# A change to a kernel

A Trainium2 kernel in raw Bass. Each change is traced through the code before it is run; then its result is given, and at the end why.

## The inputs

From the reference program:

~~~python
kernel_name = 'mk_conv_seq_d2_conv_nchw512_r2_a267be'
~~~

The reference program's inputs, by name, type and shape:

~~~text
x: float32 [8, 256, 32, 32]
L0_conv_gamma: float32 [256]
L0_conv_beta: float32 [256]
L0_conv_w_qkv: float32 [768, 256]
L0_conv_b_qkv: float32 [768]
L0_conv_w_proj: float32 [256, 256]
L0_conv_b_proj: float32 [256]
L1_conv_gn_w: float32 [256]
L1_conv_gn_b: float32 [256]
L1_conv_qkv_w: float32 [768, 256]
L1_conv_proj_w: float32 [256, 256]
L1_conv_proj_b: float32 [256]
~~~

## The kernel

This version passes the check below.

~~~python
from contextlib import ExitStack
import numpy as np
import concourse.bass as bass
from concourse import mybir
F32 = mybir.dt.float32
F32R = mybir.dt.float32r
ALU = mybir.AluOpType
ACT = mybir.ActivationFunctionType
AX = mybir.AxisListType
LAYERS, B, C, S = 2, 8, 256, 1024
HEADS, GROUPS = 8, 32
EPS = 1e-5
HD = C // HEADS
SCALE = float(HD) ** -0.5
P = 128
CT = C // P
HG = HEADS // CT
NT = S // P
HALF = 512
NH = S // HALF
BLOCKS = LAYERS * B
SLOTS = BLOCKS * CT
UNITS = NH * NT * HG
KROWS = 3 * HD
MROW = KROWS
POOLED = 6
ADDS = POOLED - 1
QUARTERS = 2 * NH
STAGE_DMAS = 2 * 3
MAX_BANKS = 3
MAX_GROUP = HG * NH
PV_AT = 3
SUMS_AT = 5
MAX_FROM, MAX_TO = 4, 62
FIRST_AT = (9, 14, 19, 24)
QK_AT = (34, 41, 48, 55)
STEP = 2
GN_AT = 22
LOOP_FROM, LOOP_SLOTS = 1, 4
LOOPS = (SLOTS - 4) // LOOP_SLOTS
class Slot:
    def __init__(self, n, j, phase):
        self.n, self.j = n, j
        self.g = phase % 2
        self.qk = phase % 2
        self.v = (phase // 2) % 2
        self.phase = phase
def plain(n):
    return Slot(n, n // 2, n % 4)
def looped(i, k):
    return Slot(LOOP_SLOTS * i + LOOP_FROM + k, 2 * i + (LOOP_FROM + k) // 2, (LOOP_FROM + k) % 4)
def run_slots(eng, slot):
    slot(plain(0), first=True)
    with eng.Fori(0, LOOPS) as i:
        for k in range(LOOP_SLOTS):
            slot(looped(i, k))
    for n in range(LOOP_FROM + LOOPS * LOOP_SLOTS, SLOTS):
        slot(plain(n), has_next=n + 1 < SLOTS, has_second=n + 2 < SLOTS)
def max_units_at(u):
    if not MAX_FROM <= u < MAX_TO:
        return range(0)
    span = MAX_TO - MAX_FROM
    return range((u - MAX_FROM) * UNITS // span, (u - MAX_FROM + 1) * UNITS // span)
MAX_ROWS_AT = {}
for _e in range(NT):
    _u = next(u for u in range(UNITS) if (_e + 1) * MAX_GROUP - 1 in max_units_at(u))
    MAX_ROWS_AT[min(_u + 2, UNITS - 1)] = _e
def attention_layers(nc, x, w_qkv, w_proj, pars, bias_v, bias_proj, ident_in, group_in, out):
    nc.disable_value_cache = True
    ctx = ExitStack()
    with ctx:
        def sb(name, shape, dt=F32):
            return ctx.enter_context(nc.sbuf_tensor(name, shape, dt))
        def bank(name):
            return ctx.enter_context(nc.psum_tensor(name, [P, HALF], F32))
        def sem(name):
            return ctx.enter_context(nc.semaphore(name))
        between = nc.dram_tensor("between", [B, CT, P, S], F32).ap()
        wq = sb("wq", [P, CT, 3 * C])
        wp = sb("wp", [P, CT, C])
        bv = sb("bv", [P, HALF])
        par = sb("par", [P, 2, 8])
        bp = sb("bp", [P, CT])
        ident = sb("ident", [P, P])
        group = sb("group", [P, P])
        ones = sb("ones", [P, HD])
        eps = sb("eps", [P, CT])
        neg_half = sb("neg_half", [P, CT])
        xn = sb("xn", [P, CT, S])
        stats = sb("stats", [P, CT, NH, 6])
        mv = sb("mv", [P, CT, QUARTERS, 2])
        sq4 = sb("sq4", [P, CT, QUARTERS])
        inv_count = sb("inv_count", [P, CT, QUARTERS])
        sq = sb("sq", [P, CT])
        gm = sb("gm", [P, CT, 2])
        var = sb("var", [P, CT])
        rstd = sb("rstd", [P, CT])
        gn_a = sb("gn_a", [P, CT])
        gn_c = sb("gn_c", [P, CT])
        stage = {w: sb("stage_" + w, [P, S], F32R) for w in ("qh", "ql", "kh", "kl")}
        qs = [sb(f"qs{b}", [P, HG, S], F32R) for b in range(2)]
        ks = [sb(f"ks{b}", [P, HG, S], F32R) for b in range(2)]
        v = [sb(f"v{b}", [P, NT, C]) for b in range(2)]
        pt = [sb(f"pt{b}", [P, HG, HALF]) for b in range(4)]
        acc = sb("acc", [P, HG, HALF])
        raw_max = sb("raw_max", [P, 2, NT // NH, NH])
        neg_max = sb("neg_max", [P, 2, NT // NH])
        raw = sb("raw", [P, HALF])
        turned = sb("turned", [P, HALF])
        rden = sb("rden", [P, HALF // HD])
        att = sb("att", [P, CT, S])
        res = sb("res", [P, CT * NH, HALF])
        ps_t = [bank(f"ps_t{b}") for b in range(2)]
        ps_m = [bank(f"ps_m{b}") for b in range(MAX_BANKS)]
        ps_v = bank("ps_v")
        ps_d = bank("ps_d")
        ps_a = bank("ps_a")
        loaded = sem("constants_loaded")
        weights = sem("weights_loaded")
        wproj_loaded = sem("wproj_loaded")
        x_loaded = sem("x_loaded")
        res_loaded = sem("res_loaded")
        stored = sem("stored")
        staged = [sem(f"staged_head{h}") for h in range(HG)]
        const_dve = sem("const_dve")
        bn_done = sem("bn_done")
        mv_done = sem("mv_done")
        gm_ready = sem("gm_ready")
        gm_done = sem("gm_done")
        gn_step = sem("gn_step")
        xn_done = sem("xn_done")
        qk_ready = sem("qk_ready")
        qkh_done = sem("qkh_done")
        qkl_done = sem("qkl_done")
        v_ready = sem("v_ready")
        v_done = sem("v_done")
        proj_ready = sem("proj_ready")
        proj_done = sem("proj_done")
        sm_ready = sem("sm_ready")
        max_done = sem("max_done")
        neg_done = sem("neg_done")
        mrow_ready = sem("mrow_ready")
        mrow_done = sem("mrow_done")
        st_ready = sem("st_ready")
        exp_done = sem("exp_done")
        pv_done = sem("pv_done")
        pool_added = sem("pool_added")
        sum_ready = sem("sum_ready")
        raw_done = sem("raw_done")
        divide_step = sem("divide_step")
        norm_done = sem("norm_done")
        block = ctx.enter_context(nc.Block())
        @block.sync
        def _(sp):
            sp.dma_start(ident[:, :], ident_in).then_inc(loaded, 16)
            sp.dma_start(group[:, :], group_in).then_inc(loaded, 16)
            def load_block(layer, src, image, parity):
                for ct in range(CT):
                    sp.dma_start(xn[:, ct, :], src[image, ct]).then_inc(x_loaded, 16)
                sp.dma_start(par[:, parity, :], pars[layer]).then_inc(x_loaded, 16)
            def load_weights(layer):
                sp.dma_start(wq[:, :, :], w_qkv[layer]).then_inc(weights, 16)
                sp.dma_start(bv[:, :], bias_v[layer]).then_inc(weights, 16)
            def load_residual(layer, src, image):
                for ct in range(CT):
                    sp.dma_start(res[:, NH * ct:NH * ct + NH, :],
                                 src[image, ct].rearrange("p (h s) -> p h s", h=NH)).then_inc(res_loaded, 16)
                sp.dma_start(bp[:, :], bias_proj[layer]).then_inc(res_loaded, 16)
            def store_block(dst, j, image):
                for piece in range(CT * NH):
                    sp.wait_ge(proj_done, CT * NH * j + piece + 1)
                    h, ct = piece // CT, piece % CT
                    sp.dma_start(dst[image, ct][:, h * HALF:(h + 1) * HALF],
                                 res[:, NH * ct + h, :]).then_inc(stored, 16)
            def stage_slot(n, b):
                sp.wait_ge(qkl_done, 4 * n + 4)
                for h in range(HG):
                    for dst, parts in ((ks[b], ("kh", "kl", "kh")), (qs[b], ("qh", "qh", "ql"))):
                        for r, part in enumerate(parts):
                            sp.dma_start(dst[HD * r:HD * (r + 1), h, :].bitcast(F32),
                                         stage[part][HD * h:HD * (h + 1), :].bitcast(F32)).then_inc(staged[h], 16)
            load_weights(0)
            load_block(0, x, 0, 0)
            sp.dma_start(wp[:, :, :], w_proj[0]).then_inc(wproj_loaded, 16)
            stage_slot(0, 0)
            stage_slot(1, 1)
            sp.wait_ge(qk_ready, 8)
            load_block(0, x, 1, 1)
            def body(i, next_layer, done_layer):
                nsrc = x if next_layer == 0 else between
                dsrc, ddst = (x, between) if done_layer == 0 else (between, out)
                for k in range(LOOP_SLOTS):
                    s = looped(i, k)
                    sp.wait_ge(st_ready, UNITS * s.n)
                    stage_slot(s.n + 1, 1 - s.qk)
                    if s.g == 1:
                        continue
                    sp.wait_ge(qk_ready, 4 * (2 * s.j + 2))
                    if isinstance(i, int) and s.j == B - 1:
                        sp.wait_ge(v_done, 4 * B)
                        load_weights(1)
                        sp.wait_ge(weights, 64)
                    load_block(next_layer, nsrc, s.j + 1 - B * next_layer, 1 - s.v)
                    if not (isinstance(s.j, int) and s.j < 2):
                        sp.wait_ge(stored, 16 * CT * NH * (s.j - 1))
                    load_residual(done_layer, dsrc, s.j - 1 - B * done_layer)
                    store_block(ddst, s.j - 1, s.j - 1 - B * done_layer)
                    if isinstance(i, int) and s.j == B:
                        sp.dma_start(wp[:, :, :], w_proj[1]).then_inc(wproj_loaded, 16)
                        sp.wait_ge(wproj_loaded, 32)
            turn = B // 2 - 1
            body(0, 0, 0)
            with sp.Fori(1, turn) as i:
                body(i, 0, 0)
            body(turn, 1, 0)
            with sp.Fori(turn + 1, LOOPS) as i:
                body(i, 1, 1)
            for n in range(LOOP_FROM + LOOPS * LOOP_SLOTS, SLOTS):
                s = plain(n)
                if n + 1 < SLOTS:
                    sp.wait_ge(st_ready, UNITS * n)
                    stage_slot(n + 1, 1 - s.qk)
                if s.g == 0:
                    sp.wait_ge(stored, 16 * CT * NH * (s.j - 1))
                    load_residual(1, between, s.j - 1 - B)
                    store_block(out, s.j - 1, s.j - 1 - B)
            sp.wait_ge(stored, 16 * CT * NH * (BLOCKS - 1))
            load_residual(1, between, B - 1)
            store_block(out, BLOCKS - 1, B - 1)
            sp.wait_ge(stored, 16 * CT * NH * BLOCKS)
        @block.tensor
        def _(pe):
            def aux_free(mrows, sums, stats_done=None):
                if not (isinstance(mrows, int) and mrows == 0):
                    pe.wait_ge(mrow_done, mrows)
                if not (isinstance(sums, int) and sums == 0):
                    pe.wait_ge(norm_done, sums)
                if stats_done is not None:
                    pe.wait_ge(gm_done, stats_done)
            def scores_t(s, u):
                hf, t, h = u // (NT * HG), u // HG % NT, u % HG
                if not (isinstance(s.n, int) and UNITS * s.n + u < 2):
                    pe.wait_ge(exp_done, UNITS * s.n + u - 1)
                if t == 0:
                    pe.wait_ge(mrow_done, NT * s.n + NH * h + hf + 1)
                pe.matmul(ps_t[u % 2][:, :], ks[s.qk][0:KROWS + 1, h, t * P:(t + 1) * P],
                          qs[s.qk][0:KROWS + 1, h, hf * HALF:(hf + 1) * HALF],
                          start=True, stop=True).then_inc(st_ready, 1)
            def scores_for_max(n, b, w):
                h, t, kf = w // (NT * NH), w // NH % NT, w % NH
                if w % (NT * NH) == 0:
                    pe.wait_ge(staged[h], 16 * STAGE_DMAS * (n + 1))
                if w >= MAX_BANKS:
                    pe.wait_ge(max_done, UNITS * n + w - MAX_BANKS + 1)
                elif not (isinstance(n, int) and n == 0):
                    last = max(x for x in range(UNITS) if x % MAX_BANKS == w)
                    pe.wait_ge(max_done, UNITS * (n - 1) + last + 1)
                pe.matmul(ps_m[w % MAX_BANKS][:, :], qs[b][0:KROWS, h, t * P:(t + 1) * P],
                          ks[b][0:KROWS, h, kf * HALF:(kf + 1) * HALF],
                          start=True, stop=True).then_inc(sm_ready, 1)
            def max_rows(n, e, sums, stats_done=None):
                pe.wait_ge(neg_done, NT * n + e + 1)
                aux_free(NT * n + e, sums, stats_done)
                for t in range(NT // NH):
                    mm = pe.matmul(ps_a[MROW:MROW + 1, t * P:(t + 1) * P], neg_max[:, e % 2, t:t + 1],
                                   ident[:, :], start=True, stop=True)
                mm.then_inc(mrow_ready, 1)
            def weighted_values(s, hf, t):
                half = NH * s.n + hf
                pe.wait_ge(exp_done, HG * (NT * half + t + 1))
                if t == 0:
                    if not (isinstance(half, int) and half == 0):
                        pe.wait_ge(raw_done, half)
                    if hf == 0:
                        pe.wait_ge(v_done, 4 * s.j + 4)
                for h in range(HG):
                    c = (s.g * HG + h) * HD
                    mm = pe.matmul(ps_v[HD * h:HD * (h + 1), :], v[s.v][:, t, c:c + HD],
                                   pt[t % 4][:, h, :], start=(t == 0), stop=(t == NT - 1))
                mm.then_inc(pv_done, 1)
            def sums(s, hf, mrows):
                half = NH * s.n + hf
                pe.wait_ge(pool_added, ADDS * half + ADDS)
                aux_free(mrows, half)
                tiles = [pt[t % 4] for t in range(POOLED, NT)] + [acc]
                for k, tile in enumerate(tiles):
                    for h in range(HG):
                        mm = pe.matmul(ps_a[HD * h:HD * (h + 1), :], ones[:, :], tile[:, h, :],
                                       start=(k == 0), stop=(k == len(tiles) - 1))
                mm.then_inc(sum_ready, 1)
            def project_qk(g, r, kt):
                which, hf = r // NH, r % NH
                c = which * C + g * P
                mm = pe.matmul(ps_d[:, :], wq[:, kt, c:c + P], xn[:, kt, hf * HALF:(hf + 1) * HALF],
                               start=(kt == 0), stop=(kt == CT - 1))
                if kt == CT - 1:
                    mm.then_inc(qk_ready, 1)
            def project_v(r, t):
                for kt in range(CT):
                    mm = pe.matmul(ps_d[:, t * C:(t + 1) * C], xn[:, kt, (2 * r + t) * P:(2 * r + t + 1) * P],
                                   wq[:, kt, 2 * C:3 * C], start=(kt == 0), stop=(kt == CT - 1))
                if t == 1:
                    mm.then_inc(v_ready, 1)
            def project_out(piece, kt):
                hf, ct = piece // CT, piece % CT
                mm = pe.matmul(ps_d[:, :], wp[:, kt, ct * P:(ct + 1) * P],
                               att[:, kt, hf * HALF:(hf + 1) * HALF], start=(kt == 0), stop=(kt == CT - 1))
                if kt == CT - 1:
                    mm.then_inc(proj_ready, 1)
            def group_stats(j, mrows, nsums):
                pe.wait_ge(mv_done, MV_STEPS * (j + 1))
                aux_free(mrows, nsums)
                for quarter in range(QUARTERS):
                    mm = pe.matmul(ps_a[:, 0:2 * CT], group[:, :], mv[:, :, quarter, :],
                                   start=(quarter == 0), stop=(quarter == QUARTERS - 1))
                mm.then_inc(gm_ready, 1)
            def slot(s, first=False, has_next=True, has_second=True):
                prev = None if first else Slot(s.n - 1, s.j - (1 - s.g), (s.phase + 3) % 4)
                nsums = NH * s.n
                mrows = NT * (s.n + 1)
                stats_done = None
                for u in range(UNITS):
                    scores_t(s, u)
                    if u == SUMS_AT and not first:
                        sums(prev, NH - 1, mrows)
                    if u == SUMS_AT + UNITS // NH:
                        sums(s, 0, mrows_now(s, u) if has_next else mrows)
                        nsums = nsums + 1
                    if u % HG == PV_AT:
                        done = u // HG - 1
                        if done >= 0:
                            weighted_values(s, done // NT, done % NT)
                        elif not first:
                            weighted_values(prev, NH - 1, NT - 1)
                    if has_next:
                        for w in max_units_at(u):
                            scores_for_max(s.n + 1, 1 - s.qk, w)
                        if u in MAX_ROWS_AT:
                            max_rows(s.n + 1, MAX_ROWS_AT[u], nsums, stats_done)
                            stats_done = None
                    if s.g == 0 and has_second and u == GN_AT:
                        group_stats(s.j + 1, mrows_now(s, u, True), nsums)
                        stats_done = s.j + 2
                    if s.g == 0 and not first and u in FIRST_AT:
                        piece = FIRST_AT.index(u)
                        j = s.j - 1
                        if piece == 0:
                            pe.wait_ge(qkl_done, 4 * (s.n + 1) + 4)
                            pe.wait_ge(norm_done, NH * s.n)
                        else:
                            pe.wait_ge(proj_done, 4 * j + piece)
                        project_out(piece, 0)
                    if s.g == 0 and not first and u - STEP in FIRST_AT:
                        project_out(FIRST_AT.index(u - STEP), 1)
                    if s.g == 1 and has_second and u in FIRST_AT:
                        r = FIRST_AT.index(u)
                        if r == 0:
                            pe.wait_ge(qkl_done, 4 * (s.n + 1) + 4)
                        else:
                            pe.wait_ge(v_done, 4 * (s.j + 1) + r)
                        project_v(r, 0)
                    if s.g == 1 and has_second and u - STEP in FIRST_AT:
                        project_v(FIRST_AT.index(u - STEP), 1)
                    if has_second and u in QK_AT:
                        r = QK_AT.index(u)
                        if r == 0:
                            if s.g == 0:
                                pe.wait_ge(xn_done, CT * (s.j + 2))
                                if not first:
                                    pe.wait_ge(proj_done, 4 * s.j)
                            else:
                                pe.wait_ge(v_done, 4 * (s.j + 1) + 4)
                        else:
                            pe.wait_ge(qkl_done, 4 * (s.n + 2) + r)
                        project_qk(s.g, r, 0)
                    if has_second and u - STEP in QK_AT:
                        project_qk(s.g, QK_AT.index(u - STEP), 1)
            def mrows_now(s, u, with_u=False):
                return NT * (s.n + 1) + sum(1 for at in MAX_ROWS_AT if at < u + with_u)
            pe.wait_ge(loaded, 32)
            pe.wait_ge(const_dve, CONSTANTS)
            group_stats(0, 0, 0)
            pe.wait_ge(weights, 32)
            pe.wait_ge(wproj_loaded, 16)
            pe.wait_ge(xn_done, CT)
            for r in range(4):
                if r:
                    pe.wait_ge(qkl_done, r)
                for kt in range(CT):
                    project_qk(0, r, kt)
            for r in range(4):
                if r == 0:
                    pe.wait_ge(qkl_done, 4)
                else:
                    pe.wait_ge(v_done, r)
                for t in range(2):
                    project_v(r, t)
            for r in range(4):
                if r == 0:
                    pe.wait_ge(v_done, 4)
                else:
                    pe.wait_ge(qkl_done, 4 + r)
                for kt in range(CT):
                    project_qk(1, r, kt)
            for w in range(UNITS):
                scores_for_max(0, 0, w)
                if w % MAX_GROUP == MAX_GROUP - 1:
                    max_rows(0, w // MAX_GROUP, 0, 1)
            run_slots(pe, slot)
            last = plain(SLOTS - 1)
            weighted_values(last, NH - 1, NT - 1)
            sums(last, NH - 1, NT * SLOTS)
            for piece in range(CT * NH):
                j = BLOCKS - 1
                if piece == 0:
                    pe.wait_ge(norm_done, NH * SLOTS)
                    pe.wait_ge(proj_done, 4 * j)
                else:
                    pe.wait_ge(proj_done, 4 * j + piece)
                for kt in range(CT):
                    project_out(piece, kt)
        @block.scalar
        def _(act):
            def exp(s, u):
                half_of, t, h = u // (NT * HG), u // HG % NT, u % HG
                half = NH * s.n + half_of
                started = not (isinstance(half, int) and half == 0 and t < 4)
                if h == 0 and started:
                    act.wait_ge(pv_done, NT * half + t - 3)
                    if t >= 4:
                        act.wait_ge(pool_added, ADDS * half + max(1, t - 4))
                    elif t + 4 < POOLED:
                        act.wait_ge(pool_added, ADDS * (half - 1) + t + 4)
                    else:
                        act.wait_ge(sum_ready, half)
                act.wait_ge(st_ready, UNITS * s.n + u + 1)
                act.activation(pt[t % 4][:, h, :], ps_t[u % 2][:, :], ACT.Exp, scale=SCALE).then_inc(exp_done, 1)
            def max_row(n, b, e):
                h, hf = e // NH, e % NH
                act.wait_ge(mrow_ready, NT * n + e + 1)
                act.activation(qs[b][MROW:MROW + 1, h, hf * HALF:(hf + 1) * HALF], ps_a[MROW:MROW + 1, :],
                               ACT.Identity).then_inc(mrow_done, 1)
            def values_out(half):
                act.wait_ge(pv_done, NT * half + NT)
                if not (isinstance(half, int) and half == 0):
                    act.wait_ge(norm_done, half)
                act.activation(raw[:, :], ps_v[:, :], ACT.Identity).then_inc(raw_done, 1)
            def qk_high(n, g, parity, r):
                which, hf = r // NH, r % NH
                if r == 0 and not (isinstance(n, int) and n == 0):
                    for h in range(HG):
                        act.wait_ge(staged[h], 16 * STAGE_DMAS * n)
                act.wait_ge(qk_ready, 4 * n + r + 1)
                dst = stage["qh" if which == 0 else "kh"]
                act.activation(dst[:, hf * HALF:(hf + 1) * HALF], ps_d[:, :], ACT.Identity,
                               bias=par[:, parity, 4 + 2 * which + g:5 + 2 * which + g]).then_inc(qkh_done, 1)
            def group_stats_out(j):
                act.wait_ge(gm_ready, j + 1)
                act.activation(gm[:, :, :], ps_a[:, 0:2 * CT].rearrange("p (c k) -> p c k", c=CT),
                               ACT.Identity).then_inc(gm_done, 1)
            def normalise(j):
                act.wait_ge(gn_step, GN_STEPS * (j + 1))
                for ct in range(CT):
                    act.activation(xn[:, ct, :], xn[:, ct, :], ACT.Identity, scale=gn_a[:, ct:ct + 1],
                                   bias=gn_c[:, ct:ct + 1]).then_inc(xn_done, 1)
            def slot(s, first=False, has_next=True, has_second=True):
                for u in range(UNITS):
                    exp(s, u)
                    if u == PV_AT and not first:
                        values_out(NH * s.n - 1)
                    if u == PV_AT + UNITS // NH:
                        values_out(NH * s.n)
                    if has_next and u in MAX_ROWS_AT:
                        max_row(s.n + 1, 1 - s.qk, MAX_ROWS_AT[u])
                    if s.g == 0 and has_second and u == GN_AT:
                        group_stats_out(s.j + 1)
                    if s.g == 0 and has_second and u == GN_AT + 4:
                        normalise(s.j + 1)
                    if has_second and u - STEP in QK_AT:
                        qk_high(s.n + 2, s.g, 1 - s.v, QK_AT.index(u - STEP))
            group_stats_out(0)
            normalise(0)
            for r in range(4):
                qk_high(0, 0, 0, r)
            for r in range(4):
                qk_high(1, 1, 0, r)
            for e in range(NT):
                max_row(0, 0, e)
            run_slots(act, slot)
            values_out(NH * SLOTS - 1)
        @block.vector
        def _(dve):
            dve.memset(ones[:, :], 1.0).then_inc(const_dve, 1)
            dve.memset(neg_half[:, :], -0.5).then_inc(const_dve, 1)
            dve.memset(eps[:, :], EPS).then_inc(const_dve, 1)
            dve.memset(inv_count[:, :, :], QUARTERS / S).then_inc(const_dve, 1)
            for b in range(2):
                dve.memset(ks[b][MROW:MROW + 1, :, :].bitcast(F32), 1.0).then_inc(const_dve, 1)
                dve.memset(qs[b][MROW:MROW + 1, :, :].bitcast(F32), 0.0).then_inc(const_dve, 1)
            def max_unit(n, w):
                e, t, kf = w // MAX_GROUP, w // NH % (NT // NH), w % NH
                dve.wait_ge(sm_ready, UNITS * n + w + 1)
                if w % MAX_GROUP == 0 and not (isinstance(n, int) and NT * n + e < 2):
                    dve.wait_ge(neg_done, NT * n + e - 1)
                dve.tensor_reduce(raw_max[:, e % 2, t, kf:kf + 1], ps_m[w % MAX_BANKS][:, :], AX.X, ALU.max)\
                   .then_inc(max_done, 1)
                if w % MAX_GROUP == MAX_GROUP - 1:
                    dve.wait_ge(max_done, UNITS * n + w + 1)
                    if not (isinstance(n, int) and NT * n + e < 2):
                        dve.wait_ge(mrow_ready, NT * n + e - 1)
                    dve.tensor_reduce(neg_max[:, e % 2, :], raw_max[:, e % 2, :, :], AX.X, ALU.max,
                                      negate=True).then_inc(neg_done, 1)
            def qk_low(n, g, parity, r):
                which, hf = r // NH, r % NH
                cols = slice(hf * HALF, (hf + 1) * HALF)
                hi, lo = (stage["qh"], stage["ql"]) if which == 0 else (stage["kh"], stage["kl"])
                dve.wait_ge(qkh_done, 4 * n + r + 1)
                dve.scalar_tensor_tensor(out=lo[:, cols], in0=ps_d[:, :],
                                         scalar=par[:, parity, 4 + 2 * which + g:5 + 2 * which + g],
                                         in1=hi[:, cols].bitcast(F32), op0=ALU.add,
                                         op1=ALU.subtract).then_inc(qkl_done, 1)
            def v_out(j, parity, r):
                dve.wait_ge(v_ready, 4 * j + r + 1)
                dve.tensor_tensor(v[parity][:, 2 * r:2 * r + 2, :], ps_d[:, :].rearrange("p (t c) -> p t c", t=2),
                                  bv[:, :].rearrange("p (t c) -> p t c", t=2), ALU.add).then_inc(v_done, 1)
            def channel_stats(j):
                dve.wait_ge(x_loaded, 48 * (j + 1))
                for ct in range(CT):
                    for hf in range(NH):
                        dve.bn_stats(stats[:, ct, hf, :], xn[:, ct, hf * HALF:(hf + 1) * HALF]).then_inc(bn_done, 1)
            def divide(half, g, hf):
                dve.wait_ge(sum_ready, half + 1)
                dve.transpose(turned[:, :], ps_a[:, :]).then_inc(divide_step, 1)
                dve.wait_ge(divide_step, 3 * half + 1)
                dve.reciprocal(rden[:, :], turned[:, 0:HALF:HD]).then_inc(divide_step, 1)
                dve.wait_ge(divide_step, 3 * half + 2)
                dve.transpose(ps_a[:, :], rden[:, :].unsqueeze(2).to_broadcast([P, HALF // HD, HD]))\
                   .then_inc(divide_step, 1)
                dve.wait_ge(raw_done, half + 1)
                dve.wait_ge(divide_step, 3 * half + 3)
                dve.tensor_tensor(att[:, g, hf * HALF:(hf + 1) * HALF], raw[:, :], ps_a[:, :],
                                  ALU.mult).then_inc(norm_done, 1)
            def project_out(j, piece):
                hf, ct = piece // CT, piece % CT
                if piece == 0:
                    dve.wait_ge(res_loaded, 48 * (j + 1))
                dve.wait_ge(proj_ready, 4 * j + piece + 1)
                r = res[:, NH * ct + hf, :]
                dve.scalar_tensor_tensor(out=r, in0=ps_d[:, :], scalar=bp[:, ct:ct + 1], in1=r,
                                         op0=ALU.add, op1=ALU.add).then_inc(proj_done, 1)
            def slot(s, first=False, has_next=True, has_second=True):
                for u in range(UNITS):
                    if u == SUMS_AT and not first:
                        divide(NH * s.n - 1, 1 - s.g, NH - 1)
                    if u == SUMS_AT + UNITS // NH:
                        if s.g == 0 and not first:
                            dve.wait_ge(proj_ready, 4 * s.j)
                        divide(NH * s.n, s.g, 0)
                    if has_next:
                        for w in max_units_at(u):
                            max_unit(s.n + 1, w)
                    if s.g == 0 and not first and u - STEP in FIRST_AT:
                        project_out(s.j - 1, FIRST_AT.index(u - STEP))
                    if s.g == 0 and has_second and u == GN_AT - 8:
                        channel_stats(s.j + 1)
                    if s.g == 1 and has_second and u - STEP in FIRST_AT:
                        v_out(s.j + 1, 1 - s.v, FIRST_AT.index(u - STEP))
                    if has_second and u - STEP in QK_AT:
                        qk_low(s.n + 2, s.g, 1 - s.v, QK_AT.index(u - STEP))
            channel_stats(0)
            for r in range(4):
                qk_low(0, 0, 0, r)
            dve.wait_ge(weights, 32)
            for r in range(4):
                v_out(0, 0, r)
            for r in range(4):
                qk_low(1, 1, 0, r)
            for w in range(UNITS):
                max_unit(0, w)
            run_slots(dve, slot)
            divide(NH * SLOTS - 1, 1, NH - 1)
            for piece in range(CT * NH):
                project_out(BLOCKS - 1, piece)
        @block.gpsimd
        def _(pool):
            def mean_square(j):
                pool.wait_ge(bn_done, CT * NH * (j + 1))
                parts = stats[:, :, :, :].rearrange("p c h (o k) -> p c (h o) k", o=2)
                mean, m2 = parts[:, :, :, 1], parts[:, :, :, 2]
                pool.tensor_tensor(sq4[:, :, :], mean, mean, ALU.mult).then_inc(mv_done, 1)
                pool.tensor_tensor(mv[:, :, :, 1], m2, inv_count[:, :, :], ALU.mult).then_inc(mv_done, 1)
                pool.tensor_copy(mv[:, :, :, 0], mean).then_inc(mv_done, 1)
                pool.wait_ge(mv_done, MV_STEPS * j + 3)
                pool.tensor_tensor(mv[:, :, :, 1], mv[:, :, :, 1], sq4[:, :, :], ALU.add).then_inc(mv_done, 1)
            def scale_and_shift(j, parity):
                pool.wait_ge(gm_done, j + 1)
                step = [0]
                def then(ins):
                    ins.then_inc(gn_step, 1)
                    step[0] += 1
                    pool.wait_ge(gn_step, GN_STEPS * j + step[0])
                then(pool.tensor_tensor(sq[:, :], gm[:, :, 0], gm[:, :, 0], ALU.mult))
                then(pool.tensor_tensor(var[:, :], gm[:, :, 1], sq[:, :], ALU.subtract))
                then(pool.tensor_tensor(var[:, :], var[:, :], eps[:, :], ALU.add))
                then(pool.tensor_tensor(rstd[:, :], var[:, :], neg_half[:, :], ALU.pow))
                then(pool.tensor_tensor(gn_a[:, :], rstd[:, :], par[:, parity, 0:2], ALU.mult))
                then(pool.tensor_tensor(sq[:, :], gm[:, :, 0], gn_a[:, :], ALU.mult))
                then(pool.tensor_tensor(gn_c[:, :], par[:, parity, 2:4], sq[:, :], ALU.subtract))
            def add(half, t):
                pool.wait_ge(exp_done, HG * (NT * half + t + 1))
                if t == 1:
                    if not (isinstance(half, int) and half == 0):
                        pool.wait_ge(sum_ready, half)
                    a = pt[0]
                else:
                    pool.wait_ge(pool_added, ADDS * half + t - 1)
                    a = acc
                pool.tensor_tensor(acc[:, :, :], a[:, :, :], pt[t % 4][:, :, :], ALU.add).then_inc(pool_added, 1)
            def slot(s, first=False, has_next=True, has_second=True):
                for hf in range(NH):
                    for t in range(1, POOLED):
                        add(NH * s.n + hf, t)
                        if s.g == 0 and has_second and hf == 0 and t == 2:
                            mean_square(s.j + 1)
                        if s.g == 0 and has_second and hf == 0 and t == 3:
                            scale_and_shift(s.j + 1, 1 - s.v)
            pool.wait_ge(const_dve, CONSTANTS)
            mean_square(0)
            scale_and_shift(0, 0)
            run_slots(pool, slot)
MV_STEPS = 4
GN_STEPS = 7
CONSTANTS = 8
_OUT = (B, C, 32, 32)
def kernel(x, L0_conv_gamma, L0_conv_beta, L0_conv_w_qkv, L0_conv_b_qkv, L0_conv_w_proj, L0_conv_b_proj,
           L1_conv_gn_w, L1_conv_gn_b, L1_conv_qkv_w, L1_conv_proj_w, L1_conv_proj_b):
    import concourse.bacc as bacc
    from concourse.bass_utils import run_bass_kernel_spmd
    def tiles(a):
        return np.ascontiguousarray(a.reshape(CT, P, -1).transpose(1, 0, 2))
    def qkv(w):
        return tiles(w.reshape(HEADS, 3, HD, C).transpose(3, 1, 0, 2).reshape(C, 3 * C))
    def columns(a):
        return a.reshape(CT, P).T
    no_bias = np.zeros(3 * C, np.float32)
    biases = [np.asarray(b).reshape(HEADS, 3, HD).transpose(1, 0, 2).reshape(3, C)
              for b in (L0_conv_b_qkv, no_bias)]
    norms = [(L0_conv_gamma, L0_conv_beta), (L1_conv_gn_w, L1_conv_gn_b)]
    arrays = {
        "x_dram": np.ascontiguousarray(np.asarray(x).reshape(B, CT, P, S)),
        "w_qkv_dram": np.stack([qkv(np.asarray(w)) for w in (L0_conv_w_qkv, L1_conv_qkv_w)]),
        "w_proj_dram": np.stack([tiles(np.asarray(w).T) for w in (L0_conv_w_proj, L1_conv_proj_w)]),
        "pars_dram": np.stack([np.concatenate([columns(np.asarray(a)) for a in (g, b, bias[0], bias[1])], axis=1)
                               for (g, b), bias in zip(norms, biases)]),
        "bias_v_dram": np.stack([np.ascontiguousarray(np.broadcast_to(np.tile(bias[2], HALF // C), (P, HALF)))
                                 for bias in biases]),
        "bias_proj_dram": np.stack([np.ascontiguousarray(columns(np.asarray(b)))
                                    for b in (L0_conv_b_proj, L1_conv_proj_b)]),
        "ident_dram": np.eye(P, dtype=np.float32),
        "group_dram": np.kron(np.eye(P * GROUPS // C), np.full((C // GROUPS,) * 2, GROUPS / C / QUARTERS)).astype(np.float32),
    }
    nc = bacc.Bacc("TRN2", target_bir_lowering=False, num_devices=1)
    args = [nc.dram_tensor(name, a.shape, F32, kind="ExternalInput").ap() for name, a in arrays.items()]
    out = nc.dram_tensor("out_dram", [B, CT, P, S], F32, kind="ExternalOutput").ap()
    attention_layers(nc, *args, out)
    r = run_bass_kernel_spmd(nc, [arrays], core_ids=[0])
    return r.results[0]["out_dram"].reshape(_OUT)
~~~

## The check

Each version is built for the chip and then run in the instruction-level simulator with its race detector on. The run must end, and the outputs must be finite and agree with the reference within bounds. A version can fail by a data race, a semaphore race, a deadlock, NaN or inf, wrong values, a read of memory that it has not written, or a refusal by the build. The simulator fills memory that was never written with NaN and refuses most reads of bytes that still belong to an earlier tile.

## Change 1, to the kernel above

~~~diff
--- before.py
+++ after.py
@@ -23,19 +23,20 @@
 UNITS = NH * NT * HG
 KROWS = 3 * HD
 MROW = KROWS
-POOLED = 6
+POOLED = 7
 ADDS = POOLED - 1
 QUARTERS = 2 * NH
 STAGE_DMAS = 2 * 3
 MAX_BANKS = 3
 MAX_GROUP = HG * NH
+LATER = 1
 PV_AT = 3
-SUMS_AT = 5
+SUMS_AT = 9
 MAX_FROM, MAX_TO = 4, 62
-FIRST_AT = (9, 14, 19, 24)
-QK_AT = (34, 41, 48, 55)
+FIRST_AT = (12, 17, 22, 27)
+QK_AT = (33, 40, 47, 54)
 STEP = 2
-GN_AT = 22
+GN_AT = 20
 LOOP_FROM, LOOP_SLOTS = 1, 4
 LOOPS = (SLOTS - 4) // LOOP_SLOTS
 class Slot:
@@ -102,7 +103,7 @@
         ks = [sb(f"ks{b}", [P, HG, S], F32R) for b in range(2)]
         v = [sb(f"v{b}", [P, NT, C]) for b in range(2)]
         pt = [sb(f"pt{b}", [P, HG, HALF]) for b in range(4)]
-        acc = sb("acc", [P, HG, HALF])
+        acc = [sb(f"acc{b}", [P, HG, HALF]) for b in range(NH)]
         raw_max = sb("raw_max", [P, 2, NT // NH, NH])
         neg_max = sb("neg_max", [P, 2, NT // NH])
         raw = sb("raw", [P, HALF])
@@ -282,7 +283,7 @@
                 half = NH * s.n + hf
                 pe.wait_ge(pool_added, ADDS * half + ADDS)
                 aux_free(mrows, half)
-                tiles = [pt[t % 4] for t in range(POOLED, NT)] + [acc]
+                tiles = [pt[t % 4] for t in range(POOLED, NT)] + [acc[hf]]
                 for k, tile in enumerate(tiles):
                     for h in range(HG):
                         mm = pe.matmul(ps_a[HD * h:HD * (h + 1), :], ones[:, :], tile[:, h, :],
@@ -466,18 +467,19 @@
             def slot(s, first=False, has_next=True, has_second=True):
                 for u in range(UNITS):
                     exp(s, u)
-                    if u == PV_AT and not first:
+                    if u == PV_AT + LATER and not first:
                         values_out(NH * s.n - 1)
-                    if u == PV_AT + UNITS // NH:
+                    if u == PV_AT + LATER + UNITS // NH:
                         values_out(NH * s.n)
-                    if has_next and u in MAX_ROWS_AT:
-                        max_row(s.n + 1, 1 - s.qk, MAX_ROWS_AT[u])
-                    if s.g == 0 and has_second and u == GN_AT:
+                    for at, e in MAX_ROWS_AT.items():
+                        if has_next and u == min(at + LATER, UNITS - 1):
+                            max_row(s.n + 1, 1 - s.qk, e)
+                    if s.g == 0 and has_second and u == GN_AT + LATER:
                         group_stats_out(s.j + 1)
                     if s.g == 0 and has_second and u == GN_AT + 4:
                         normalise(s.j + 1)
-                    if has_second and u - STEP in QK_AT:
-                        qk_high(s.n + 2, s.g, 1 - s.v, QK_AT.index(u - STEP))
+                    if has_second and u - STEP - LATER in QK_AT:
+                        qk_high(s.n + 2, s.g, 1 - s.v, QK_AT.index(u - STEP - LATER))
             group_stats_out(0)
             normalise(0)
             for r in range(4):
@@ -550,23 +552,23 @@
                                          op0=ALU.add, op1=ALU.add).then_inc(proj_done, 1)
             def slot(s, first=False, has_next=True, has_second=True):
                 for u in range(UNITS):
-                    if u == SUMS_AT and not first:
+                    if u == SUMS_AT + LATER and not first:
                         divide(NH * s.n - 1, 1 - s.g, NH - 1)
-                    if u == SUMS_AT + UNITS // NH:
+                    if u == SUMS_AT + LATER + UNITS // NH:
                         if s.g == 0 and not first:
                             dve.wait_ge(proj_ready, 4 * s.j)
                         divide(NH * s.n, s.g, 0)
                     if has_next:
                         for w in max_units_at(u):
                             max_unit(s.n + 1, w)
-                    if s.g == 0 and not first and u - STEP in FIRST_AT:
-                        project_out(s.j - 1, FIRST_AT.index(u - STEP))
+                    if s.g == 0 and not first and u - STEP - LATER in FIRST_AT:
+                        project_out(s.j - 1, FIRST_AT.index(u - STEP - LATER))
                     if s.g == 0 and has_second and u == GN_AT - 8:
                         channel_stats(s.j + 1)
-                    if s.g == 1 and has_second and u - STEP in FIRST_AT:
-                        v_out(s.j + 1, 1 - s.v, FIRST_AT.index(u - STEP))
-                    if has_second and u - STEP in QK_AT:
-                        qk_low(s.n + 2, s.g, 1 - s.v, QK_AT.index(u - STEP))
+                    if s.g == 1 and has_second and u - STEP - LATER in FIRST_AT:
+                        v_out(s.j + 1, 1 - s.v, FIRST_AT.index(u - STEP - LATER))
+                    if has_second and u - STEP - 2 * LATER in QK_AT:
+                        qk_low(s.n + 2, s.g, 1 - s.v, QK_AT.index(u - STEP - 2 * LATER))
             channel_stats(0)
             for r in range(4):
                 qk_low(0, 0, 0, r)
@@ -606,20 +608,20 @@
                 then(pool.tensor_tensor(gn_a[:, :], rstd[:, :], par[:, parity, 0:2], ALU.mult))
                 then(pool.tensor_tensor(sq[:, :], gm[:, :, 0], gn_a[:, :], ALU.mult))
                 then(pool.tensor_tensor(gn_c[:, :], par[:, parity, 2:4], sq[:, :], ALU.subtract))
-            def add(half, t):
+            def add(half, hf, t):
                 pool.wait_ge(exp_done, HG * (NT * half + t + 1))
                 if t == 1:
-                    if not (isinstance(half, int) and half == 0):
-                        pool.wait_ge(sum_ready, half)
+                    if not (isinstance(half, int) and half < NH):
+                        pool.wait_ge(sum_ready, half - 1)
                     a = pt[0]
                 else:
                     pool.wait_ge(pool_added, ADDS * half + t - 1)
-                    a = acc
-                pool.tensor_tensor(acc[:, :, :], a[:, :, :], pt[t % 4][:, :, :], ALU.add).then_inc(pool_added, 1)
+                    a = acc[hf]
+                pool.tensor_tensor(acc[hf][:, :, :], a[:, :, :], pt[t % 4][:, :, :], ALU.add).then_inc(pool_added, 1)
             def slot(s, first=False, has_next=True, has_second=True):
                 for hf in range(NH):
                     for t in range(1, POOLED):
-                        add(NH * s.n + hf, t)
+                        add(NH * s.n + hf, hf, t)
                         if s.g == 0 and has_second and hf == 0 and t == 2:
                             mean_square(s.j + 1)
                         if s.g == 0 and has_second and hf == 0 and t == 3:
~~~

### Trace

1. The diff, in order:
   - Constants: `POOLED` 6→7 (so `ADDS` 6), `LATER = 1`, `SUMS_AT` 9, `FIRST_AT` (12,17,22,27), `QK_AT` (33,40,47,54), `GN_AT` 20.
   - SBUF: `acc` becomes two tiles, read by `sums` as `acc[hf]`.
   - Scalar queue: `values_out`, `max_row` (except at key 63, where it stays), `group_stats_out` and `qk_high` move one unit later. `normalise` stays at `GN_AT + 4`.
   - Vector queue: `divide`, `project_out` and `v_out` move one unit later, `qk_low` two. `channel_stats` stays at `GN_AT - 8` = 12.
   - Pool: `add` writes `acc[hf]`, and its `sum_ready` wait drops from `half` to `half - 1`.
   - Bank involved: `ps_a`, shared by sums, max rows and group statistics.

2. Sizes: HG = 4, NT = 8, NH = 2, UNITS = 64, HD = 32. The new `acc` tile adds 4·512·4 = 8192 bytes per partition. The large tiles come to about 187,500 bytes: qs, ks and pt 32 KiB each; stage, v and both acc 16 KiB each; xn, att and res 8 KiB each; wq 6 KiB; the rest about 7 KiB. The usable space on trn2 is about 208 KiB, so this fits.

3. Is `acc[hf]` overwritten while still read? `pool.wait_ge(sum_ready, half - 1)` means halves 0 to half−2 are summed, and half−2 is the previous user of that tile. Halves 0 and 1 have no earlier user. The first write at t=1 reads `pt[0]` and `pt[1]`, so acc is never read unwritten. Closed.

4. Can `pool_added` be misread, now that t=1 of a half may start while t=6 of the half before is in flight? Both increments come from the one Pool queue. The Trainium skill's kernel-author page for PSUM calls that queue strict FIFO, and each core takes the instructions in turn, so completions follow in order. The count 6·half + 1 at t=2 still needs both. Closed.

5. Are the `pt` buffers free when exp writes them?
   - Next half t=0,1,2 reuse tiles 4,5,6, which are read by adds 4,5,6. The waits are `ADDS * (half - 1) + t + 4`, that is +4, +5, +6.
   - t=3 has 3+4 = 7, not below 7, so it waits `sum_ready >= half`. Tile 7 is the only one that `sums` reads from pt.
   - Within a half, t=4..7 need 1,1,2,3 adds, as written.
   - Order: exp t=3 is unit 12 of a half, and sums is issued at unit 9, so no cycle arises here.

6. Where do max rows fall? `MAX_ROWS_AT` comes from `max_units_at`, with span 58. For e=0, w=7 lies at u=11 (7·64//58 = 7, 8·64//58 = 8), giving key 13. For e=1, w=15 lies at u=18 (14·64//58 = 15, 15·64//58 = 16), giving key 20. The rest are 27, 34, 42, 49, 56, 63. These keys are not altered by the diff.

7. On the tensor queue, u=20 in a g=0 slot now holds two items that write `ps_a`, in this order: `max_rows(s.n + 1, MAX_ROWS_AT[u], ...)` for e=1, then, since `u == GN_AT`, `group_stats(s.j + 1, mrows_now(s, u, True), nsums)`. Which rows does the second require? `mrows_now` counts keys `at < u + with_u` = 21, so 13 and 20: 8·(n+1) + 2. In slot 0 that is `pe.wait_ge(mrow_done, 10)`.

8. Who supplies `mrow_done` = 10? The prelude gives 8 from its eight `max_row(0, 0, e)`. In slot 0 the scalar queue gives the ninth for e=0 at u = 13+1 = 14, and the tenth for e=1 at u = min(20+1, 63) = 21. At u=21 the scalar loop first runs `exp(s, u)`, which does `act.wait_ge(st_ready, UNITS * s.n + u + 1)`, that is 22.

9. Who supplies `st_ready` = 22? The increment belongs to `scores_t(s, 21)`, the first item of tensor iteration u=21. That matmul stands behind the group_stats wait of iteration u=20. Only `scores_t` increments `st_ready`, and by then 21 have been issued (units 0 to 20).

10. Could another item bring the tenth row earlier? `max_row` is the only place that increments `mrow_done`, and in the loop it sits under `u == min(at + LATER, UNITS - 1)`, which for at=20 is only 21. Could the wait be skipped? `aux_free` skips only when the integer is 0, and here it is 10. So tensor waits for scalar's row 1, scalar waits for score unit 21, and that unit is queued behind tensor's wait. In the earlier code the row copy was at scalar u=20 and group_stats at tensor u=22, so the copy needed only score unit 20.

11. Is slot 0 certain to reach that point? Slot 0 is g=0 with has_second true. `mv_done` needs `channel_stats(1)` on Vector at u=12, whose load SP issues after `qk_ready` 8. Pool's `mean_square(1)` follows add t=2, which needs exp units up to 11. Max rows e=0 at u=13 needs `neg_done` from Vector u=11, with no sum due at u=9 in the first slot. Nothing earlier blocks, and none of these steps races.

12. Remaining places, briefly.
   - `sums` at u=41 counts four rows, the last copied at scalar u=35, which is fine.
   - `max_rows` at u=42 needs the Vector divide at u=42, which waits on sums at u=41 and `values_out` at scalar u=36, also fine.
   - `qk_low` lands at 37, 44, 51, 58, and the following tensor projections at 40, 47, 54 wait on `qkl_done`.
   - `v_out` at 15, 20, 25, 30 precedes the waits at 17, 22, 27, 33.

13. Weighing: buffer and counter changes close. The coincidence of `GN_AT` = 20 with a max-row key of 20, against a copy delayed to unit 21, closes a cycle in slot 0 on every schedule. No fault met earlier was found. The forecast is a hang: tensor, scalar and then the other engines stop in the first slot.

Verdict before the run: it deadlocks (chance of passing: 2 in 100).

### Result

The version deadlocked.

~~~text
DeadlockException: Deadlock detected!
simulate(): machine quiescent with 60 timeline(s) still parked — deadlock:
  core 0 I-115: parked on SemWait { wait: SyncWait { sync_type: semaphore, id: 129, ant_name: Some("st_ready"), wait_mode: sem_ge_imm, wait_value: Some(64), wait_reg: None }, receive_overhead_ns: 0 }
  core 0 I-11703: parked on SemWait { wait: SyncWait { sync_type: semaphore, id: 129, ant_name: Some("st_ready"), wait_mode: sem_ge_imm, wait_value: Some(22), wait_reg: None }, receive_overhead_ns: 8 }
  core 0 I-1678: parked on SemWait { wait: SyncWait { sync_type: semaphore, id: 128, ant_name: Some("mrow_done"), wait_mode: sem_ge_imm, wait_value: Some(10), wait_reg: None }, receive_overhead_ns: 29 }
[cut]
~~~

## Trying a fix

Steps 7 to 10 already found this fault. The message shows `mrow_done` awaited at 10, tensor's `group_stats`, and `st_ready` at 22, scalar's `exp(s, 21)`. The 64 fits SP's first loop wait; the rest is cut. `GN_AT` must exceed key 20.

~~~diff
--- before.py
+++ after.py
@@ -37,5 +37,5 @@
 QK_AT = (33, 40, 47, 54)
 STEP = 2
-GN_AT = 20
+GN_AT = 21
 LOOP_FROM, LOOP_SLOTS = 1, 4
 LOOPS = (SLOTS - 4) // LOOP_SLOTS
~~~

Tensor now issues `scores_t(s, 21)` before `group_stats`, so `st_ready` reaches 22, scalar copies row 1 and `mrow_done` reaches 10. The required count is unchanged. Statistics leave `ps_a` at scalar unit 22, before the rows of 27; `channel_stats` moves to 13 and `normalise` to 25, before the projection at 33. No space is added. The remaining risk is a hidden race in the unordered neighbouring Pool adds; their tiles are distinct and their increments share one queue. Chance of passing: 88 in 100.

The patched version passed the check.

The pass confirms that `GN_AT = 21` breaks the cycle in every slot that the check ran; no chip ran the patched version. The patch cures the fault and adds no wait. It gives up one unit of the earlier issue of the statistics. "`GN_AT` must exceed key 20" is too strong: at 19 the wait would count only key 13 and ask for 9 in slot 0, copied at scalar unit 14; that was not run.

## Why change 1 failed

A score unit is issued ahead of the other items of its tensor iteration, and the scalar queue waits for it before a row copy. A counted row copied at scalar unit c therefore needs its tensor wait at unit c or later. `LATER` moved the copy for key 20 past `GN_AT = 20`. Before, copy 20 and wait 22 left two units. A chip would hang too: the queue order and semaphore counts close the cycle on any schedule.

The trace in hindsight. Steps 7 to 9 decided it: the wait for 10, the copy at scalar u=21, and score unit 21 behind the wait. Two side figures of step 2 are false. "the rest about 7 KiB": wp, bv, raw and turned alone are 8192 bytes, and ident, group, ones and the small tiles bring the rest to 9872, for a total of 188,048 bytes, still within about 208 KiB. "about 187,500 bytes": the sizes that the step lists add up to about 185,300, its 7 KiB included. The patched version keeps the two `acc` tiles, `POOLED = 7` and the `half - 1` wait. It passed, so the simulator objects to none of them, and moving `GN_AT` was enough.

To carry over. When one engine's copies are delayed by a unit and issue points are moved, check for each counted wait that the last increment it counts hangs on no instruction queued behind that wait, especially where an issue point lands on the same unit as a counted row.
